# A change to a kernel

A Trainium2 kernel in Tile for eight cores. Each change is traced through the code before it is run; then its result is given, and at the end why.

## The inputs

The reference program's inputs, by name, type and shape, before any split over the cores:

~~~text
x: bfloat16 [1, 256, 512]
ctx_1024: bfloat16 [1, 25088, 512]
L0_xattn_Wq: bfloat16 [128, 512]
L0_xattn_bq: bfloat16 [128]
L0_xattn_Wk: bfloat16 [128, 512]
L0_xattn_bk: bfloat16 [128]
L0_xattn_Wv: bfloat16 [512, 512]
L0_xattn_bv: bfloat16 [512]
L0_attn_w_q: bfloat16 [1024, 512]
L0_attn_w_kv: bfloat16 [128, 512]
L0_attn_w_out: bfloat16 [512, 1024]
L0_attn_ln_g: bfloat16 [512]
L0_attn_ln_b: bfloat16 [512]
L0_attn_lno_g: bfloat16 [512]
L0_attn_lno_b: bfloat16 [512]
L0_ffn_gate_w: bfloat16 [512, 64]
L0_ffn_shared_gate_w: bfloat16 [512, 1]
L0_ffn_shared_gate_up_w: bfloat16 [512, 2048]
L0_ffn_shared_down_w: bfloat16 [1024, 512]
L0_ffn_expert_gate_up_w: bfloat16 [64, 512, 512]
L0_ffn_expert_down_w: bfloat16 [64, 256, 512]
~~~

## The kernel

This version passes the check below.

~~~python
import math
import concourse.bass as bass
from concourse import mybir
from concourse.masks import make_identity
BF = mybir.dt.bfloat16
F32 = mybir.dt.float32
I32 = mybir.dt.int32
ACTF = mybir.ActivationFunctionType
ALU = mybir.AluOpType
ET = mybir.EngineType
AX = mybir.AxisListType
GROUPS = [list(range(8))]
CORES = ("core_a", "core_b", "hbm")
SL = 3136
EPS = 1e-5
CHUNKS = [(0, 256), (256, 256)] + [(512 + 512 * i, 512) for i in range(5)] + [(3072, 64)]
ROUNDS = 2
def input_shard_spec():
    return {
        "ctx_1024": (None, CORES, None),
        "L0_ffn_shared_down_w": (CORES, None),
    }
def kernel(tc, ins, outs):
    nc = tc.nc
    V, S, PE, G, SY = nc.vector, nc.scalar, nc.tensor, nc.gpsimd, nc.sync
    x = ins["x"][0]
    ctx = ins["ctx_1024"][0]
    egw = ins["L0_ffn_expert_gate_up_w"]
    edw = ins["L0_ffn_expert_down_w"]
    def exchange(recv_tile, send_tile, how, pattern, stream):
        with tc.collective(replica_groups=GROUPS, shared_outs=[recv_tile], sems=1, stream=stream) as cc:
            (recv,) = cc.sems
            inc = cc.remote_dma_broadcast_einops(recv_tile, send_tile, remote_sem=recv, **{how: pattern})
            cc.wait_inc(recv, inc, acquire=[recv_tile])
    with (
        tc.manual_schedule(engines={ET.PE, ET.Activation, ET.DVE, ET.SP}),
        tc.sbuf_pool(name="w", bufs=1) as W,
        tc.sbuf_pool(name="t", bufs=1) as T,
    ):
        wrm = W.tile([128, 512], BF, name="wrm")
        V.memset(wrm[:], 0.0)
        xn_ = [W.tile([128, 512], BF, name=f"xn{a}") for a in range(2)]
        for a in range(2):
            SY.dma_start(out=xn_[a][:], in_=x[a * 128 : a * 128 + 128, :])
        wk2 = W.tile([128, 2, 512], BF, name="wk2")
        S.dma_start(out=wk2[:, 0, :], in_=ins["L0_xattn_Wk"][:, :])
        S.dma_start(out=wk2[:, 1, :], in_=ins["L0_xattn_Wq"][:, :])
        dummy = W.tile([128, 2], F32, name="dummy")
        S.activation(dummy[:, 0:1], wrm[:, 0:1], ACTF.Sigmoid)
        rows = W.tile([2, 128], BF, name="rows")
        S.dma_start(out=rows[0:1, :], in_=ins["L0_xattn_bq"][:].rearrange("(o p) -> o p", o=1))
        S.dma_start(out=rows[1:2, :], in_=ins["L0_xattn_bk"][:].rearrange("(o p) -> o p", o=1))
        cT = W.tile([128, 4, SL], BF, name="cT")
        cN = W.tile([128, 25, 512], BF, name="cN")
        def load_t(ci):
            s0, n = CHUNKS[ci]
            SY.dma_start_transpose(out=cT[:, :, s0 : s0 + n], in_=ctx[s0 : s0 + n, :])
        def load_n(ci):
            s0, n = CHUNKS[ci]
            t0, m = s0 // 128, n // 128
            if m:
                SY.dma_start(out=cN[:, t0 : t0 + m, :], in_=ctx[s0 : s0 + m * 128, :].rearrange("(a p) f -> p a f", p=128))
            else:
                SY.dma_start(out=cN[:n, t0, :], in_=ctx[s0 : s0 + n, :])
        load_t(0)
        load_t(1)
        load_n(0)
        load_t(2)
        load_n(1)
        load_n(2)
        for ci in range(3, 6):
            load_t(ci)
            load_n(ci)
        rows2 = W.tile([20, 128], BF, name="rows2")
        for i, nm in enumerate(("ln_g", "ln_b", "lno_g", "lno_b")):
            SY.dma_start(out=rows2[4 * i : 4 * i + 4, :], in_=ins["L0_attn_" + nm][:].rearrange("(o p) -> o p", o=4))
        SY.dma_start(out=rows2[16:20, :], in_=ins["L0_ffn_shared_gate_w"].rearrange("(o p) u -> o (p u)", o=4))
        for ci in range(6, len(CHUNKS)):
            load_t(ci)
            load_n(ci)
        wv2 = W.tile([128, 4, 512], BF, name="wv2")
        SY.dma_start(out=wv2[:], in_=ins["L0_xattn_Wv"].rearrange("(a p) f -> p a f", p=128))
        wkv2 = W.tile([128, 512], BF, name="wkv2")
        SY.dma_start(out=wkv2[:], in_=ins["L0_attn_w_kv"][:, :])
        wvT = W.tile([128, 5, 512], BF, name="wvT")
        bvb = W.tile([128, 512], BF, name="bvb")
        SY.dma_start(out=bvb[:], in_=ins["L0_xattn_bv"][:].partition_broadcast(128))
        pid_sy = SY.partition_id()
        xct = W.tile([128, 128], BF, name="xct")
        for c in range(4):
            SY.dma_start(out=xct[c * 32 : c * 32 + 32, :], in_=x[bass.ds(pid_sy * 32, 32), c * 128 : c * 128 + 128])
        wq2 = W.tile([128, 8, 512], BF, name="wq2")
        wq_src = ins["L0_attn_w_q"].rearrange("(a p) f -> p a f", p=128)
        for a in range(0, 8, 4):
            SY.dma_start(out=wq2[:, a : a + 4, :], in_=wq_src[:, a : a + 4, :])
        gw = W.tile([128, 4, 64], BF, name="gw")
        SY.dma_start(out=gw[:], in_=ins["L0_ffn_gate_w"].rearrange("(k p) e -> p k e", p=128))
        ident = W.tile([128, 128], BF, name="ident")
        make_identity(nc, ident[:])
        nhalf = W.tile([128, 2], F32, name="nhalf")
        G.memset(nhalf[:], -0.5)
        ip = W.tile([128, 1], I32, name="ip")
        G.iota(ip[:], pattern=[[0, 1]], base=0, channel_multiplier=1)
        r8 = W.tile([128, 8], F32, name="r8")
        G.iota(r8[:], pattern=[[1, 8]], base=0, channel_multiplier=0, allow_small_or_imprecise_dtypes=True)
        r256 = W.tile([128, 256], F32, name="r256")
        G.iota(r256[:], pattern=[[1, 256]], base=0, channel_multiplier=0, allow_small_or_imprecise_dtypes=True)
        sel0 = W.tile([16, 4, 4, 32], F32, name="sel0")
        G.iota(sel0[:], pattern=[[4, 4], [1, 4], [0, 32]], base=0, channel_multiplier=-1, allow_small_or_imprecise_dtypes=True)
        zacc = T.tile([128, 2, 256], F32, name="zacc")
        G.memset(zacc[:], 0.0)
        with tc.psum_pool(name="ps1", bufs=1, reuse_waits="tile") as PS:
            def warm(n):
                pw_ = PS.tile([128, 512], F32, name="pw_", tag="warm")
                for _ in range(n):
                    PE.matmul(pw_[:], lhsT=wrm[:, :128], rhs=wrm[:], start=True, stop=True)
            st = T.tile([128, 2, 6], F32, name="st")
            mv = T.tile([128, 2, 2], F32, name="mv")
            rs = [T.tile([128, 1], F32, name=f"rs{a}") for a in range(2)]
            xq = [T.tile([128, 512], BF, name=f"xq{a}") for a in range(2)]
            qnT = [T.tile([128, 4, 128], BF, name=f"qnT{a}") for a in range(2)]
            qpT = T.tile([128, 256], BF, name="qpT")
            vecs = W.tile([128, 8], F32, name="vecs")
            bq, bk = vecs[:, 0:1], vecs[:, 1:2]
            wkqT = [W.tile([128, 4, 128], BF, name=f"wkqT{i}") for i in range(2)]
            wkT, wqT = wkqT
            kps = {}
            def kp_mm(ci):
                s0, n = CHUNKS[ci]
                kp = PS.tile([128, 512], F32, name="kp", tag="kp", bufs=2)
                for k in range(4):
                    PE.matmul(kp[:, :n], lhsT=wkT[:, k, :], rhs=cT[:, k, s0 : s0 + n], start=k == 0, stop=k == 3)
                return kp
            def kp_evac(ci, kp):
                n = CHUNKS[ci][1]
                kpT = T.tile([128, 512], BF, name="kpT", bufs=4)
                if ci < 2:
                    S.activation(kpT[:, :n], kp[:, :n], ACTF.Identity, bias=bk)
                else:
                    V.tensor_scalar(out=kpT[:, :n], in0=kp[:, :n], scalar1=bk, scalar2=None, op0=ALU.add)
                kps[ci] = kpT
            def do_kp(ci):
                kp_evac(ci, kp_mm(ci))
            for a in range(2):
                V.bn_stats(out=st[:, a, :], in_=xn_[a][:])
                V.bn_aggr(out=mv[:, a, :], in_=st[:, a, :])
                V.tensor_scalar(out=rs[a][:], in0=mv[:, a, 1:2], scalar1=EPS, scalar2=None, op0=ALU.add)
                G.tensor_tensor(out=rs[a][:], in0=rs[a][:], in1=nhalf[:, 0:1], op=ALU.pow)
            warm(6)
            def turn_w(i):
                pt = PS.tile([128, 4, 128], BF, name="pt", tag="z", bufs=3)
                for k in range(4):
                    PE.transpose(pt[:, k, :], wk2[:, i, k * 128 : k * 128 + 128], ident[:])
                S.copy(wkqT[i][:], pt[:])
            def scale_x(a):
                V.tensor_scalar(out=xq[a][:], in0=xn_[a][:], scalar1=mv[:, a, 0:1], scalar2=rs[a][:], op0=ALU.subtract, op1=ALU.mult)
            def turn_x(a):
                pt = PS.tile([128, 4, 128], BF, name="pt", tag="z", bufs=3)
                for k in range(4):
                    PE.transpose(pt[:, k, :], xq[a][:, k * 128 : k * 128 + 128], ident[:])
                V.tensor_copy(out=qnT[a][:], in_=pt[:])
            def proj_q(a):
                pq = PS.tile([128, 128], F32, name="pq", tag="z", bufs=3)
                for k in range(4):
                    PE.matmul(pq[:], lhsT=wqT[:, k, :], rhs=qnT[a][:, k, :], start=k == 0, stop=k == 3)
                V.tensor_scalar(out=qpT[:, a * 128 : a * 128 + 128], in0=pq[:], scalar1=bq, scalar2=None, op0=ALU.add)
            turn_w(0)
            scale_x(0)
            scale_x(1)
            kp0 = kp_mm(0)
            turn_w(1)
            turn_x(0)
            prow = PS.tile([128, 16], BF, name="prow", tag="z", bufs=3)
            PE.transpose(prow[:, :2], rows[:, :], ident[:2, :2])
            S.copy(vecs[:, :2], prow[:, :2])
            kp_evac(0, kp0)
            turn_x(1)
            proj_q(0)
            proj_q(1)
            kp_evac(1, kp_mm(1))
            acc = [PS.tile([128, 512], F32, name=f"acc{b}") for b in range(2)]
            sc = 1.0 / math.sqrt(128.0)
            units = []
            for ci, (s0, n) in enumerate(CHUNKS):
                for h in range(0, n, 256):
                    units.append((ci, h, [128, 128] if n - h >= 256 else [n - h]))
            def do_z(u):
                ci, h, tiles = units[u]
                p, nt = tiles[0], len(tiles)
                pz = PS.tile([128, 2, 256], F32, name="pz", tag="z", bufs=3)
                for t in range(nt):
                    PE.matmul(pz[:p, t, :], lhsT=kps[ci][:, h + t * 128 : h + t * 128 + p], rhs=qpT[:], start=True, stop=True)
                z = T.tile([128, 2, 256], BF, name="z", bufs=4)
                S.activation(z[:p, :nt, :], pz[:p, :nt, :], ACTF.Sigmoid, scale=sc)
                return z
            ipf = W.tile([128, 2], F32, name="ipf")
            sgwb = W.tile([128, 4, 128], BF, name="sgwb")
            sel = W.tile([16, 4, 128], BF, name="sel")
            gct = W.tile([128, 4, 128], F32, name="gct")
            blk = W.tile([128, 4, 32], F32, name="blk")
            mask = W.tile([128, 2, 256], BF, name="mask")
            tri = W.tile([64, 64], BF, name="tri")
            jrow = W.tile([64, 8], F32, name="jrow")
            icol = W.tile([64, 1], BF, name="icol")
            ones = W.tile([128, 16], BF, name="ones")
            pidf = W.tile([128, 1], F32, name="pidf")
            pid_g = G.partition_id()
            G.tensor_copy(out=pidf[:], in_=r8[:, bass.ds(pid_g, 1)])
            def consts_a():
                ipm = W.tile([128, 1], I32, name="ipm")
                V.tensor_single_scalar(ipm[:], ip[:], 31, op=ALU.bitwise_and)
                V.tensor_copy(out=ipf[:, 0:1], in_=ipm[:])
                V.tensor_copy(out=ipf[:, 1:2], in_=ip[:])
                V.memset(ones[:], 1.0)
                V.tensor_scalar(
                    out=blk[:],
                    in0=r256[:, 0:32].unsqueeze(1).to_broadcast([128, 4, 32]),
                    scalar1=ipf[:, 0:1],
                    scalar2=1.0 / 512,
                    op0=ALU.is_equal,
                    op1=ALU.mult,
                )
            def consts_b():
                thr = W.tile([128, 1], F32, name="thr")
                V.scalar_tensor_tensor(out=thr[:], in0=pidf[:], scalar=32.0, in1=ipf[:, 0:1], op0=ALU.mult, op1=ALU.add)
                for i in range(2):
                    V.tensor_scalar(out=mask[:, i, :], in0=r256[:], scalar1=thr[:], scalar2=-1e30, op0=ALU.is_gt, op1=ALU.mult)
            def consts_c():
                V.tensor_scalar(out=tri[:], in0=r256[:64, :64], scalar1=ipf[:64, 1:2], scalar2=None, op0=ALU.is_gt)
                V.tensor_scalar(out=jrow[:], in0=r8[:64, :], scalar1=8.0, scalar2=pidf[:64], op0=ALU.mult, op1=ALU.add)
                V.tensor_copy(out=icol[:], in_=ipf[:64, 1:2])
                V.tensor_scalar(out=sel[:], in0=sel0[:].rearrange("p i c t -> p i (c t)"), scalar1=0.0, scalar2=None, op0=ALU.is_equal)
            def consts_d():
                pr2 = PS.tile([128, 20], BF, name="pr2", tag="warm")
                PE.transpose(pr2[:], rows2[:], ident[:20, :20])
                S.copy(sgwb[:], pr2[:, 16:20].unsqueeze(2).to_broadcast([128, 4, 128]))
            def consts_e():
                pgb = PS.tile([128, 4, 128], F32, name="pgb", tag="warm")
                for i in range(4):
                    PE.matmul(pgb[:, i, :], lhsT=sel[:, i, :], rhs=rows2[:16, :], start=True, stop=True)
                S.copy(gct[:], pgb[:])
            consts = {4: consts_a, 5: consts_b, 6: consts_c, 7: consts_d, 8: consts_e}
            z = do_z(0)
            for u, (ci, h, tiles) in enumerate(units):
                if u == 0:
                    do_kp(2)
                if h == 0 and 3 <= ci + 1 < len(CHUNKS):
                    do_kp(ci + 1)
                zn = do_z(u + 1) if u + 1 < len(units) else None
                p, nt = tiles[0], len(tiles)
                for b in range(2):
                    for t in range(nt):
                        ti = (CHUNKS[ci][0] + h) // 128 + t
                        for c in range(2):
                            PE.matmul(
                                acc[b][:, c * 256 : c * 256 + 256],
                                lhsT=cN[:p, ti, (2 * b + c) * 128 : (2 * b + c) * 128 + 128],
                                rhs=z[:p, t, :],
                                start=ti == 0 and c == 0,
                                stop=ti == 24,
                                skip_group_check=True,
                            )
                V.tensor_tensor(out=zacc[:p, :nt, :], in0=zacc[:p, :nt, :], in1=z[:p, :nt, :], op=ALU.add)
                z = zn
                if u in consts:
                    consts[u]()
            a1a = T.tile([128, 8, 2, 32], BF, name="a1a")
            a1b_ = T.tile([128, 4096], BF, name="a1b_", tag="awo")
            a1b = a1b_[:, :768].rearrange("p (s k t) -> p s k t", s=8, k=3)
            V.tensor_tensor(
                out=a1b[:, :, 2, :],
                in0=zacc[:, 0, :].rearrange("p (s t) -> p s t", s=8),
                in1=zacc[:, 1, :].rearrange("p (s t) -> p s t", s=8),
                op=ALU.add,
            )
            S.copy(a1a[:], acc[0][:].rearrange("p (k s t) -> p s k t", k=2, s=8))
            V.tensor_copy(out=a1b[:, :, 0:2, :], in_=acc[1][:].rearrange("p (k s t) -> p s k t", k=2, s=8))
        b1a = T.tile([128, 8, 2, 32], BF, name="b1a")
        exchange(b1a[:], a1a[:], "rearrange", "R p S k t -> S p R k t", "e1a")
        b1b = T.tile([128, 8, 3, 32], BF, name="b1b")
        exchange(b1b[:], a1b, "rearrange", "R p S k t -> S p R k t", "e1b")
        wo2 = T.tile([128, 4, 1024], BF, name="wo2", tag="awo")
        wo_src = ins["L0_attn_w_out"].rearrange("(a p) f -> p a f", p=128)
        for a in range(4):
            SY.dma_start(out=wo2[:, a, :], in_=wo_src[:, a, :])
        kvb = T.tile([128, 1024 + 512], BF, name="kvb", tag="kvb")
        kvm = kvb[:, :64].rearrange("p (t n) -> p t n", t=2)
        def ln_rstd(PS, src, sums, two, meanwhile):
            floor = EPS * EPS if two else EPS
            mul = 1.0 + EPS if two else 1.0
            sq = T.tile([128, 128], F32, name="sq", bufs=2)
            V.tensor_tensor_reduce(out=sq[:], in0=src, in1=src, scale=1.0, scalar=128.0 * floor / mul, op0=ALU.mult, op1=ALU.add, accum_out=sums[:, 1:2])
            ps = PS.tile([128, 2], F32, name="lnps", tag="small", bufs=2)
            PE.matmul(ps[:], lhsT=blk[:].rearrange("p c t -> p (c t)"), rhs=sums[:], start=True, stop=True)
            mean = ps[:, 0:1]
            nv = T.tile([128, 1], F32, name="nv_", bufs=2)
            V.tensor_scalar(out=nv[:], in0=ps[:, 0:1], scalar1=ps[:, 0:1], scalar2=ps[:, 1:2], op0=ALU.mult, op1=ALU.subtract)
            v = T.tile([128, 1], F32, name="v_", bufs=2)
            V.tensor_scalar(out=v[:], in0=nv[:], scalar1=-mul, scalar2=floor, op0=ALU.mult, op1=ALU.max)
            meanwhile(mean)
            r = T.tile([128, 1], F32, name="r_", bufs=2)
            G.tensor_tensor(out=r[:], in0=v[:], in1=nhalf[:, 0:1], op=ALU.pow)
            return r[:]
        with tc.psum_pool(name="ps2", bufs=1, reuse_waits="tile") as PS:
            def wv_t(j, copy):
                tp = PS.tile([128, 2, 512], BF, name="tp", tag="tr", bufs=3)
                for i in range(2):
                    for a in range(4):
                        PE.transpose(tp[:, i, a * 128 : a * 128 + 128], wv2[:, a, (2 * j + i) * 128 : (2 * j + i) * 128 + 128], ident[:])
                copy(wvT[:, 2 * j : 2 * j + 2, :], tp[:])
            wq2T = W.tile([128, 4, 1024], BF, name="wq2T")
            def wq_t(a0, copy):
                tp = PS.tile([128, 4, 256], BF, name="tp", tag="tr", bufs=3)
                for k in range(4):
                    for a in range(2):
                        PE.transpose(tp[:, k, a * 128 : a * 128 + 128], wq2[:, a0 + a, k * 128 : k * 128 + 128], ident[:])
                copy(wq2T[:, :, a0 * 128 : a0 * 128 + 256], tp[:])
            wo2T = W.tile([128, 8, 512], BF, name="wo2T")
            def wo_t(hp, copy):
                tp = PS.tile([128, 2, 512], BF, name="tp", tag="tr", bufs=3)
                for j in range(2):
                    for c in range(4):
                        PE.transpose(tp[:, j, c * 128 : c * 128 + 128], wo2[:, c, (hp + j) * 128 : (hp + j) * 128 + 128], ident[:])
                copy(wo2T[:, hp : hp + 2, :], tp[:])
            wv_t(0, V.tensor_copy)
            wv_t(1, S.copy)
            wkvd = W.tile([128, 4, 2, 2, 64], BF, name="wkvd")
            tk = PS.tile([128, 4, 128], BF, name="tk", tag="tr", bufs=3)
            for k in range(4):
                PE.transpose(tk[:, k, :], wkv2[:, k * 128 : k * 128 + 128], ident[:])
            V.tensor_copy(out=wkvd[:, :, :, 0, :], in_=tk[:].rearrange("p k (t d) -> p k t d", t=2))
            V.tensor_copy(out=wkvd[:, :, :, 1, :], in_=wkvd[:, :, :, 0, :])
            wq_t(0, S.copy)
            tT = T.tile([128, 5, 32], BF, name="tT")
            pra = PS.tile([128, 64], F32, name="pra", tag="small", bufs=2)
            for r in range(8):
                PE.matmul(pra[:], lhsT=ident[:], rhs=b1a[:, r].rearrange("p k t -> p (k t)"), start=r == 0, stop=r == 7)
            V.tensor_copy(out=tT[:, 0:2].rearrange("p k t -> p (k t)"), in_=pra[:])
            prb = PS.tile([128, 96], F32, name="prb", tag="small", bufs=2)
            for r in range(8):
                PE.matmul(prb[:], lhsT=ident[:], rhs=b1b[:, r].rearrange("p k t -> p (k t)"), start=r == 0, stop=r == 7)
            V.tensor_copy(out=tT[:, 2:5].rearrange("p k t -> p (k t)"), in_=prb[:])
            pv = PS.tile([128, 128], F32, name="pv", tag="small", bufs=2)
            for k in range(5):
                for c in range(4):
                    rhs = wvT[:, k, c * 128 : c * 128 + 128] if k < 4 else bvb[:, c * 128 : c * 128 + 128]
                    PE.matmul(pv[c * 32 : c * 32 + 32, :], lhsT=tT[:, k, :], rhs=rhs, start=k == 0, stop=k == 4, tile_position=(0, c * 32), skip_group_check=True)
            x1 = T.tile([128, 128], F32, name="x1")
            sm1 = T.tile([128, 2], F32, name="sm1")
            V.scalar_tensor_tensor(out=x1[:], in0=pv[:], scalar=1.0, in1=xct[:], op0=ALU.mult, op1=ALU.add, accum_out=sm1[:, 0:1])
            xg1 = T.tile([128, 128], F32, name="xg1")
            def center1(mean):
                V.scalar_tensor_tensor(out=xg1[:], in0=x1[:], scalar=mean, in1=gct[:, 0, :], op0=ALU.subtract, op1=ALU.mult)
            psims = [PS.tile([128, 2, 256], F32, name="psim", tag="sim", bufs=3) for _ in range(2)]
            def put_mask(par):
                PE.matmul(psims[par][:].rearrange("p h n -> p (h n)"), lhsT=ident[:], rhs=mask[:].rearrange("p h n -> p (h n)"), start=True, stop=False, skip_group_check=True)
            wq_t(2, S.copy)
            put_mask(0)
            rstd = ln_rstd(PS, x1[:], sm1, True, center1)
            wq_t(4, S.copy)
            put_mask(1)
            wq_t(6, S.copy)
            S.activation(dummy[:, 1:2], nhalf[:, 0:1], ACTF.Exp)
            an = T.tile([128, 128], BF, name="an")
            V.scalar_tensor_tensor(out=an[:], in0=xg1[:], scalar=rstd, in1=gct[:, 1, :], op0=ALU.mult, op1=ALU.add)
            pat = PS.tile([128, 4, 32], BF, name="pat", tag="tr", bufs=3)
            PE.transpose(pat[:].rearrange("p k t -> p (k t)"), an[:], ident[:])
            aT = T.tile([128, 4, 32], BF, name="aT")
            V.tensor_copy(out=aT[:], in_=pat[:])
            pkv = PS.tile([128, 2, 32], F32, name="pkv", tag="small", bufs=2)
            for t in range(2):
                for k in range(4):
                    PE.matmul(pkv[:, t, :], lhsT=wkvd[:, k, t].rearrange("p d e -> p (d e)"), rhs=aT[:, k, :], start=k == 0, stop=k == 3)
            V.tensor_copy(out=kvm, in_=pkv[:])
            kva = T.tile([128, 8, 2, 32], BF, name="kva")
            exchange(kva[:], kvm, "repeat", "R p t n -> S p R t n", "e2")
            sgd = T.tile([128, 1024 + 512], BF, name="sgd", tag="kvb")
            sgu = sgd[:, :1024].rearrange("p (k g i) -> p k g i", k=4, g=2)
            sdn = sgd[:, 1024:]
            SY.dma_start(out=sdn, in_=ins["L0_ffn_shared_down_w"][:, :])
            sg_src = ins["L0_ffn_shared_gate_up_w"].rearrange("(k p) (g i) -> p k g i", p=128, g=2)
            for gi in range(2):
                SY.dma_start(out=sgu[:, :, gi, :], in_=sg_src[:, :, gi, bass.ds(pid_sy * 128, 128)])
            pq2 = PS.tile([128, 8, 32], F32, name="pq2", tag="small", bufs=2)
            for hp in range(8):
                for k in range(4):
                    PE.matmul(pq2[:, hp, :], lhsT=wq2T[:, k, hp * 128 : hp * 128 + 128], rhs=aT[:, k, :], start=k == 0, stop=k == 3)
            q2T = T.tile([128, 8, 32], BF, name="q2T")
            S.copy(q2T[:], pq2[:])
            wo_t(0, V.tensor_copy)
            wo_t(2, V.tensor_copy)
            x1b = T.tile([128, 128], F32, name="x1b")
            V.tensor_tensor(out=x1b[:], in0=x1[:], in1=gct[:, 3, :], op=ALU.add)
            vT = T.tile([64, 8, 32], BF, name="vT")
            S.copy(vT[:], kva[:64, :, 1, :])
            pm = T.tile([128, 4, 256], BF, name="pm")
            mx = T.tile([128, 4], F32, name="mx")
            nm = T.tile([128, 4], F32, name="nm")
            sm = T.tile([128, 4], F32, name="sm")
            rc = T.tile([128, 4], F32, name="rc")
            pn = T.tile([128, 4, 256], BF, name="pn")
            for par in range(2):
                b0 = par * 64
                for half in range(2):
                    PE.matmul(
                        psims[par][:, half, :],
                        lhsT=q2T[b0 : b0 + 64, half * 4 : half * 4 + 4, :].rearrange("p h t -> p (h t)"),
                        rhs=kva[b0 : b0 + 64, :, 0, :],
                        start=False,
                        stop=half == 1,
                        skip_group_check=True,
                    )
            v2 = T.tile([128, 2, 64], BF, name="v2")
            pvt = PS.tile([128, 2, 64], BF, name="pvt", tag="tr", bufs=3)
            for j in range(2):
                PE.transpose(pvt[:, j, :], vT[:, 4 * j : 4 * j + 4, :].rearrange("p r t -> p (r t)"), ident[:64, :64])
            for par in range(2):
                g2 = slice(2 * par, 2 * par + 2)
                V.reduce_max(out=mx[:, g2], in_=psims[par][:], axis=AX.X)
                V.tensor_scalar(out=nm[:, g2], in0=mx[:, g2], scalar1=-1.0 / 64, scalar2=None, op0=ALU.mult)
                for g in (2 * par, 2 * par + 1):
                    S.activation(pm[:, g, :], psims[par][:, g % 2, :], ACTF.Exp, bias=nm[:, g : g + 1], scale=1.0 / 64, accum_out=sm[:, g : g + 1])
            S.copy(v2[:], pvt[:])
            wo_t(4, S.copy)
            wo_t(6, S.copy)
            pT = [T.tile([128, 2, 256], BF, name=f"pT{par}") for par in range(2)]
            ppts = []
            for par in range(2):
                ppt = PS.tile([128, 2, 2, 128], BF, name="ppt", tag="sim", bufs=3)
                V.reciprocal(out=rc[:, 2 * par : 2 * par + 2], in_=sm[:, 2 * par : 2 * par + 2])
                for g in (2 * par, 2 * par + 1):
                    V.tensor_scalar(out=pn[:, g, :], in0=pm[:, g, :], scalar1=rc[:, g : g + 1], scalar2=None, op0=ALU.mult)
                    for j in range(2):
                        PE.transpose(ppt[:, j, g % 2, :], pn[:, g, j * 128 : j * 128 + 128], ident[:])
                ppts.append(ppt)
            for par in range(2):
                V.tensor_copy(out=pT[par][:], in_=ppts[par][:].rearrange("p j h r -> p j (h r)"))
            po0 = PS.tile([128, 256], F32, name="po0", tag="sim", bufs=3)
            for par in range(2):
                for j in range(2):
                    PE.matmul(po0[par * 64 : par * 64 + 64, :], lhsT=v2[:, j, :], rhs=pT[par][:, j, :], start=j == 0, stop=j == 1)
            oT = T.tile([128, 8, 32], BF, name="oT")
            V.tensor_copy(out=oT[:].rearrange("p h t -> p (h t)"), in_=po0[:])
            pa = PS.tile([128, 4, 32], F32, name="pa", tag="small", bufs=2)
            for c in range(4):
                for hp in range(8):
                    PE.matmul(pa[:, c, :], lhsT=wo2T[:, hp, c * 128 : c * 128 + 128], rhs=oT[:, hp, :], start=hp == 0, stop=hp == 7)
            at = T.tile([128, 128], BF, name="at")
            V.tensor_copy(out=at[:], in_=pa[:].rearrange("p c t -> p (c t)"))
            pat2 = PS.tile([128, 128], BF, name="pat2", tag="tr", bufs=3)
            PE.transpose(pat2[:], at[:], ident[:])
            ao = T.tile([128, 128], F32, name="ao")
            sm2 = T.tile([128, 2], F32, name="sm2")
            V.tensor_scalar(out=ao[:], in0=pat2[:], scalar1=1.0, scalar2=0.0, op0=ALU.mult, op1=ALU.add, accum_out=sm2[:, 0:1])
            x2 = T.tile([128, 128], F32, name="x2")
            xg = T.tile([128, 128], F32, name="xg")
            sm3 = T.tile([128, 2], F32, name="sm3")
            def center2(mean):
                V.scalar_tensor_tensor(out=xg[:], in0=ao[:], scalar=mean, in1=gct[:, 2, :], op0=ALU.subtract, op1=ALU.mult)
            rstd = ln_rstd(PS, ao[:], sm2, False, center2)
            V.scalar_tensor_tensor(out=x2[:], in0=xg[:], scalar=rstd, in1=x1b[:], op0=ALU.mult, op1=ALU.add, accum_out=sm3[:, 0:1])
            xc = T.tile([128, 128], F32, name="xc")
            xcb = T.tile([128, 128], BF, name="xcb")
            hc_ = T.tile([128, 4, 32], BF, name="hc_")
            def turn(src, dst):
                pht = PS.tile([128, 128], BF, name="pht", tag="tr", bufs=3)
                PE.transpose(pht[:], src[:], ident[:])
                V.tensor_copy(out=dst[:].rearrange("p k t -> p (k t)"), in_=pht[:])
            def center3(mean):
                V.tensor_scalar(out=xcb[:], in0=x2[:], scalar1=mean, scalar2=None, op0=ALU.subtract)
                V.tensor_scalar(out=xc[:], in0=x2[:], scalar1=mean, scalar2=None, op0=ALU.subtract)
            rstd = ln_rstd(PS, x2[:], sm3, False, center3)
            turn(xcb, hc_)
            plc = PS.tile([32, 64], F32, name="plc", tag="small", bufs=2)
            for k in range(4):
                PE.matmul(plc[:], lhsT=hc_[:, k, :], rhs=gw[:, k, :], start=k == 0, stop=k == 3)
            hn = T.tile([128, 128], BF, name="hn")
            V.tensor_scalar(out=hn[:], in0=xc[:], scalar1=rstd, scalar2=None, op0=ALU.mult)
            m8 = T.tile([32, 8], F32, name="m8")
            V.max(out=m8[:], in_=plc[:])
            mk = T.tile([32, 64], BF, name="mk")
            V.tensor_scalar(out=mk[:], in0=plc[:], scalar1=m8[:, 7:8], scalar2=None, op0=ALU.is_ge)
            hm = T.tile([128, 4, 32], BF, name="hm")
            turn(hn, hm)
            pn_ = PS.tile([64, 16], F32, name="pn_", tag="small", bufs=2)
            PE.matmul(pn_[:], lhsT=mk[:], rhs=ones[:32, :], start=True, stop=True)
            cm = T.tile([64, 16], BF, name="cm")
            V.tensor_copy(out=cm[:], in_=pn_[:])
            ca = T.tile([64, 8, 16], BF, name="ca")
            exchange(ca[:], cm[:], "repeat", "R p o -> S p R o", "e3c")
            hT = T.tile([128, 8, 4, 32], BF, name="hT")
            exchange(hT[:], hm[:], "repeat", "R p k t -> S p R k t", "e3")
            pl = PS.tile([32, 64], F32, name="pl", tag="small", bufs=2)
            for k in range(4):
                PE.matmul(pl[:], lhsT=hm[:, k, :], rhs=gw[:, k, :], start=k == 0, stop=k == 3)
            mxl = T.tile([32, 1], F32, name="mxl")
            V.reduce_max(out=mxl[:], in_=pl[:], axis=AX.X)
            nm8 = T.tile([32, 1], F32, name="nm8")
            V.tensor_scalar(out=nm8[:], in0=mxl[:], scalar1=-1.0, scalar2=None, op0=ALU.mult)
            ex = T.tile([32, 64], F32, name="ex")
            S.activation(ex[:], pl[:], ACTF.Exp, bias=nm8[:])
            em = T.tile([32, 64], F32, name="em")
            ws = T.tile([32, 1], F32, name="ws")
            V.scalar_tensor_tensor(out=em[:], in0=ex[:], scalar=1.0, in1=mk[:], op0=ALU.mult, op1=ALU.mult, accum_out=ws[:])
            wr = T.tile([32, 1], F32, name="wr")
            V.reciprocal(out=wr[:], in_=ws[:])
            wt = T.tile([32, 64], BF, name="wt")
            V.tensor_scalar(out=wt[:], in0=em[:], scalar1=wr[:], scalar2=None, op0=ALU.mult)
            pwt = PS.tile([64, 32], BF, name="pwt", tag="tr", bufs=3)
            PE.transpose(pwt[:], wt[:], ident[:32, :32])
            wm = T.tile([64, 32], BF, name="wm")
            V.tensor_copy(out=wm[:], in_=pwt[:])
            wT = T.tile([64, 8, 32], BF, name="wT")
            exchange(wT[:], wm[:], "repeat", "R p t -> S p R t", "e3w")
        with tc.psum_pool(name="ps3", bufs=1, reuse_waits="tile") as PS:
            def hc(k):
                return hT[:, :, k, :]
            def gate_up(lhs, tag):
                p = PS.tile([128, 256], F32, name=tag, tag=tag, bufs=2)
                for k in range(4):
                    PE.matmul(p[:], lhsT=lhs(k), rhs=hc(k), start=k == 0, stop=k == 3)
                return p
            sg_g = gate_up(lambda k: sgu[:, k, 0, :], "ga")
            cs = T.tile([64, 1], F32, name="cs")
            V.reduce_max(out=cs[:], in_=ca[:, :, 0], axis=AX.X)
            on = T.tile([64, 1], BF, name="on")
            V.tensor_scalar(out=on[:], in0=cs[:], scalar1=0.0, scalar2=None, op0=ALU.is_gt)
            pc = PS.tile([64, 16], F32, name="pc", tag="wb", bufs=2)
            PE.matmul(pc[:, 1:2], lhsT=tri[:], rhs=on[:], start=True, stop=True)
            PE.matmul(pc[0:1, 10:11], lhsT=on[:], rhs=ones[:64, 0:1], start=True, stop=True)
            rank = T.tile([64, 1], F32, name="rank")
            V.tensor_copy(out=rank[:], in_=pc[:, 1:2])
            oh = T.tile([64, 8], BF, name="oh")
            V.scalar_tensor_tensor(out=oh[:], in0=jrow[:], scalar=rank[:], in1=on[:, 0:1].to_broadcast([64, 8]), op0=ALU.is_equal, op1=ALU.mult)
            PE.matmul(pc[0:1, 2:10], lhsT=icol[:], rhs=oh[:], start=True, stop=True)
            idx = T.tile([1, 9], I32, name="idx")
            V.tensor_copy(out=idx[:], in_=pc[0:1, 2:11])
            sg_u = gate_up(lambda k: sgu[:, k, 1, :], "ua")
            eg = [W.tile([128, 4, 512], BF, name=f"eg{j}") for j in range(ROUNDS)]
            ed = [W.tile([128, 2, 512], BF, name=f"ed{j}") for j in range(ROUNDS)]
            def load_experts(js, parts):
                es = []
                for j in js:
                    e = SY.value_load(idx[0:1, j : j + 1], min_val=0, max_val=63)
                    es.append((j, e))
                    src = egw[bass.ds(e, 1), :, :].rearrange("o (k p) f -> p (o k) f", p=128)
                    n = 4 // parts
                    for i in range(parts):
                        SY.dma_start(out=eg[j % ROUNDS][:, i * n : i * n + n, :], in_=src[:, i * n : i * n + n, :])
                    parts = 1
                for j, e in es:
                    SY.dma_start(out=ed[j % ROUNDS][:], in_=edw[bass.ds(e, 1), :, :].rearrange("o (k p) f -> p (o k) f", p=128))
            load_experts(range(ROUNDS), 2)
            yac = [PS.tile([128, 512], F32, name=f"yac{b}") for b in range(2)]
            def down(wsel, act, first=False, last=False):
                for c in range(4):
                    PE.matmul(
                        yac[c // 2][:, (c % 2) * 256 : (c % 2) * 256 + 256],
                        lhsT=wsel[:, c * 128 : c * 128 + 128],
                        rhs=act[:],
                        start=first and c % 2 == 0,
                        stop=last,
                        skip_group_check=True,
                    )
            def glu(pg, pu, wbc):
                th = T.tile([128, 256], BF, name="th", bufs=3)
                S.activation(th[:], pg[:], ACTF.Tanh, scale=0.5)
                t1 = T.tile([128, 256], BF, name="t1", bufs=3)
                V.scalar_tensor_tensor(out=t1[:], in0=th[:], scalar=1.0, in1=pg[:], op0=ALU.add, op1=ALU.mult)
                t2 = T.tile([128, 256], BF, name="t2", bufs=3)
                V.scalar_tensor_tensor(out=t2[:], in0=pu[:], scalar=0.5, in1=wbc[:], op0=ALU.mult, op1=ALU.mult)
                act = T.tile([128, 256], BF, name="act", bufs=5)
                V.tensor_tensor(out=act[:], in0=t1[:], in1=t2[:], op=ALU.mult)
                return act
            psg = PS.tile([128, 256], F32, name="psg", tag="wb", bufs=2)
            for k in range(4):
                PE.matmul(psg[:], lhsT=sgwb[:, k, :], rhs=hc(k), start=k == 0, stop=k == 3)
            sth = T.tile([128, 256], F32, name="sth")
            S.activation(sth[:], psg[:], ACTF.Tanh, scale=0.5)
            swb = T.tile([128, 256], BF, name="swb")
            V.tensor_scalar(out=swb[:], in0=sth[:], scalar1=0.5, scalar2=0.5, op0=ALU.mult, op1=ALU.add)
            act = glu(sg_g, sg_u, swb)
            wbs = {}
            def weights(j):
                pw = PS.tile([128, 256], F32, name="pw", tag="wb", bufs=2)
                PE.matmul(pw[:], lhsT=oh[:, j : j + 1].to_broadcast([64, 128]), rhs=wT[:].rearrange("e r t -> e (r t)"), start=True, stop=True)
                wb = T.tile([128, 256], BF, name="wb", bufs=ROUNDS)
                S.copy(wb[:], pw[:])
                wbs[j] = wb
            for j in range(ROUNDS):
                weights(j)
            down(sdn, act, first=True)
            def experts(js):
                pend = []
                for j in js:
                    for ic in range(2):
                        pg = gate_up(lambda k: eg[j % ROUNDS][:, k, ic * 128 : ic * 128 + 128], "ga")
                        pu = gate_up(lambda k: eg[j % ROUNDS][:, k, 256 + ic * 128 : 256 + ic * 128 + 128], "ua")
                        pend.append((ed[j % ROUNDS][:, ic, :], glu(pg, pu, wbs[j])))
                for p in pend:
                    down(*p, last=p is pend[-1])
            experts(range(ROUNDS))
            n_on = nc.values_load(idx[0:1, 8:9], min_val=0, max_val=64)
            def more(j):
                with tc.If(n_on > 8 * j):
                    load_experts([j], 1)
                    weights(j)
                    experts([j])
                    if j < 7:
                        more(j + 1)
            more(ROUNDS)
            a4 = [T.tile([128, 8, 2, 32], BF, name=f"a4{b}") for b in range(2)]
            V.tensor_copy(out=a4[0][:], in_=yac[0][:].rearrange("p (k s t) -> p s k t", k=2, s=8))
            S.copy(a4[1][:], yac[1][:].rearrange("p (k s t) -> p s k t", k=2, s=8))
        b4 = T.tile([128, 8, 4, 32], BF, name="b4")
        with tc.collective(replica_groups=GROUPS, shared_outs=[b4[:]], sems=1, stream="e4") as cc:
            (recv,) = cc.sems
            inc = 0
            for b in range(2):
                inc += cc.remote_dma_broadcast_einops(b4[:, :, 2 * b : 2 * b + 2, :], a4[b][:], remote_sem=recv, rearrange="R p S k t -> S p R k t")
            cc.wait_inc(recv, inc, acquire=[b4[:]])
        with tc.psum_pool(name="ps4", bufs=1, reuse_waits="tile") as PS:
            pf = PS.tile([128, 128], F32, name="pf")
            om = T.tile([128, 128], BF, name="om")
            for r in range(8):
                PE.matmul(pf[:], lhsT=b4[:, r].rearrange("p k t -> p (k t)"), rhs=ident[:], start=r == 0, stop=r == 7)
            V.tensor_tensor(out=om[:], in0=pf[:], in1=x2[:], op=ALU.add)
        oa = T.tile([128, 8, 128], BF, name="oa")
        exchange(oa[:], om[:], "repeat", "R p f -> S p R f", "e5")
        dst = outs[0][0].rearrange("(r t) (c f) -> c t r f", t=32, c=4)
        for c in range(4):
            (SY if c % 2 == 0 else S).dma_start(out=dst[c], in_=oa[c * 32 : c * 32 + 32])
~~~

## The check

Each version is built for the chip and then run in the instruction-level simulator with its race detector on. The run must end, and the outputs must be finite and agree with the reference within bounds. A version can fail by a data race, a semaphore race, a deadlock, NaN or inf, wrong values, a read of memory that it has not written, or a refusal by the build. The simulator fills memory that was never written with NaN and refuses most reads of bytes that still belong to an earlier tile. Tile gives a tile its slot at its first write; tiles of one tag take their slots in the order in which the code first writes them, while other ready work may be reordered; a deadlock over slots is found when the kernel is built. The race detector takes semaphore waits and drains, with what follows from them, as order. Queue order serves between TensorE's matmuls and transposes, except in the row-tile case below; on another engine it does not order a compute instruction's write after an earlier compute instruction's read, whatever the distance. It also counts as data races, when nothing orders them, two engines on one PSUM bank and 32-partition quadrant, reads included; two matmuls from different row tiles of one tiling mode into one bank and quadrant; and two Pool instructions in which different Q7 cores both read or both write the same 16 partitions, the cores being counted from each operand's start partition. A wait on an engine's compute instruction covers its earlier compute instructions. Most reads of SBUF or PSUM bytes last written under another tensor's name are refused, padding included.

## Change 1, to the kernel above

~~~diff
--- before.py
+++ after.py
@@ -27,10 +27,10 @@
     ctx = ins["ctx_1024"][0]
     egw = ins["L0_ffn_expert_gate_up_w"]
     edw = ins["L0_ffn_expert_down_w"]
-    def exchange(recv_tile, send_tile, how, pattern, stream):
+    def exchange(recv_tile, send_tile, how, pattern, stream, sizes=None):
         with tc.collective(replica_groups=GROUPS, shared_outs=[recv_tile], sems=1, stream=stream) as cc:
             (recv,) = cc.sems
-            inc = cc.remote_dma_broadcast_einops(recv_tile, send_tile, remote_sem=recv, **{how: pattern})
+            inc = cc.remote_dma_broadcast_einops(recv_tile, send_tile, remote_sem=recv, sizes=sizes, **{how: pattern})
             cc.wait_inc(recv, inc, acquire=[recv_tile])
     with (
         tc.manual_schedule(engines={ET.PE, ET.Activation, ET.DVE, ET.SP}),
@@ -146,7 +146,7 @@
                 V.bn_aggr(out=mv[:, a, :], in_=st[:, a, :])
                 V.tensor_scalar(out=rs[a][:], in0=mv[:, a, 1:2], scalar1=EPS, scalar2=None, op0=ALU.add)
                 G.tensor_tensor(out=rs[a][:], in0=rs[a][:], in1=nhalf[:, 0:1], op=ALU.pow)
-            warm(6)
+            warm(9)
             def turn_w(i):
                 pt = PS.tile([128, 4, 128], BF, name="pt", tag="z", bufs=3)
                 for k in range(4):
@@ -167,14 +167,13 @@
             turn_w(0)
             scale_x(0)
             scale_x(1)
-            kp0 = kp_mm(0)
             turn_w(1)
             turn_x(0)
             prow = PS.tile([128, 16], BF, name="prow", tag="z", bufs=3)
             PE.transpose(prow[:, :2], rows[:, :], ident[:2, :2])
             S.copy(vecs[:, :2], prow[:, :2])
-            kp_evac(0, kp0)
             turn_x(1)
+            kp_evac(0, kp_mm(0))
             proj_q(0)
             proj_q(1)
             kp_evac(1, kp_mm(1))
@@ -316,12 +315,14 @@
                         PE.transpose(tp[:, k, a * 128 : a * 128 + 128], wq2[:, a0 + a, k * 128 : k * 128 + 128], ident[:])
                 copy(wq2T[:, :, a0 * 128 : a0 * 128 + 256], tp[:])
             wo2T = W.tile([128, 8, 512], BF, name="wo2T")
-            def wo_t(hp, copy):
+            def wo_mm(hp):
                 tp = PS.tile([128, 2, 512], BF, name="tp", tag="tr", bufs=3)
                 for j in range(2):
                     for c in range(4):
                         PE.transpose(tp[:, j, c * 128 : c * 128 + 128], wo2[:, c, (hp + j) * 128 : (hp + j) * 128 + 128], ident[:])
-                copy(wo2T[:, hp : hp + 2, :], tp[:])
+                return tp
+            def wo_t(hp, copy):
+                copy(wo2T[:, hp : hp + 2, :], wo_mm(hp)[:])
             wv_t(0, V.tensor_copy)
             wv_t(1, S.copy)
             wkvd = W.tile([128, 4, 2, 2, 64], BF, name="wkvd")
@@ -388,9 +389,8 @@
             q2T = T.tile([128, 8, 32], BF, name="q2T")
             S.copy(q2T[:], pq2[:])
             wo_t(0, V.tensor_copy)
-            wo_t(2, V.tensor_copy)
             x1b = T.tile([128, 128], F32, name="x1b")
-            V.tensor_tensor(out=x1b[:], in0=x1[:], in1=gct[:, 3, :], op=ALU.add)
+            G.tensor_tensor(out=x1b[:], in0=x1[:], in1=gct[:, 3, :], op=ALU.add)
             vT = T.tile([64, 8, 32], BF, name="vT")
             S.copy(vT[:], kva[:64, :, 1, :])
             pm = T.tile([128, 4, 256], BF, name="pm")
@@ -421,8 +421,8 @@
                 for g in (2 * par, 2 * par + 1):
                     S.activation(pm[:, g, :], psims[par][:, g % 2, :], ACTF.Exp, bias=nm[:, g : g + 1], scale=1.0 / 64, accum_out=sm[:, g : g + 1])
             S.copy(v2[:], pvt[:])
+            wo_t(2, S.copy)
             wo_t(4, S.copy)
-            wo_t(6, S.copy)
             pT = [T.tile([128, 2, 256], BF, name=f"pT{par}") for par in range(2)]
             ppts = []
             for par in range(2):
@@ -433,8 +433,10 @@
                     for j in range(2):
                         PE.transpose(ppt[:, j, g % 2, :], pn[:, g, j * 128 : j * 128 + 128], ident[:])
                 ppts.append(ppt)
+            tpl = wo_mm(6)
             for par in range(2):
                 V.tensor_copy(out=pT[par][:], in_=ppts[par][:].rearrange("p j h r -> p j (h r)"))
+            V.tensor_copy(out=wo2T[:, 6:8, :], in_=tpl[:])
             po0 = PS.tile([128, 256], F32, name="po0", tag="sim", bufs=3)
             for par in range(2):
                 for j in range(2):
@@ -480,14 +482,14 @@
             V.max(out=m8[:], in_=plc[:])
             mk = T.tile([32, 64], BF, name="mk")
             V.tensor_scalar(out=mk[:], in0=plc[:], scalar1=m8[:, 7:8], scalar2=None, op0=ALU.is_ge)
-            hm = T.tile([128, 4, 32], BF, name="hm")
-            turn(hn, hm)
             pn_ = PS.tile([64, 16], F32, name="pn_", tag="small", bufs=2)
             PE.matmul(pn_[:], lhsT=mk[:], rhs=ones[:32, :], start=True, stop=True)
             cm = T.tile([64, 16], BF, name="cm")
             V.tensor_copy(out=cm[:], in_=pn_[:])
             ca = T.tile([64, 8, 16], BF, name="ca")
             exchange(ca[:], cm[:], "repeat", "R p o -> S p R o", "e3c")
+            hm = T.tile([128, 4, 32], BF, name="hm")
+            turn(hn, hm)
             hT = T.tile([128, 8, 4, 32], BF, name="hT")
             exchange(hT[:], hm[:], "repeat", "R p k t -> S p R k t", "e3")
             pl = PS.tile([32, 64], F32, name="pl", tag="small", bufs=2)
@@ -499,19 +501,6 @@
             V.tensor_scalar(out=nm8[:], in0=mxl[:], scalar1=-1.0, scalar2=None, op0=ALU.mult)
             ex = T.tile([32, 64], F32, name="ex")
             S.activation(ex[:], pl[:], ACTF.Exp, bias=nm8[:])
-            em = T.tile([32, 64], F32, name="em")
-            ws = T.tile([32, 1], F32, name="ws")
-            V.scalar_tensor_tensor(out=em[:], in0=ex[:], scalar=1.0, in1=mk[:], op0=ALU.mult, op1=ALU.mult, accum_out=ws[:])
-            wr = T.tile([32, 1], F32, name="wr")
-            V.reciprocal(out=wr[:], in_=ws[:])
-            wt = T.tile([32, 64], BF, name="wt")
-            V.tensor_scalar(out=wt[:], in0=em[:], scalar1=wr[:], scalar2=None, op0=ALU.mult)
-            pwt = PS.tile([64, 32], BF, name="pwt", tag="tr", bufs=3)
-            PE.transpose(pwt[:], wt[:], ident[:32, :32])
-            wm = T.tile([64, 32], BF, name="wm")
-            V.tensor_copy(out=wm[:], in_=pwt[:])
-            wT = T.tile([64, 8, 32], BF, name="wT")
-            exchange(wT[:], wm[:], "repeat", "R p t -> S p R t", "e3w")
         with tc.psum_pool(name="ps3", bufs=1, reuse_waits="tile") as PS:
             def hc(k):
                 return hT[:, :, k, :]
@@ -520,7 +509,6 @@
                 for k in range(4):
                     PE.matmul(p[:], lhsT=lhs(k), rhs=hc(k), start=k == 0, stop=k == 3)
                 return p
-            sg_g = gate_up(lambda k: sgu[:, k, 0, :], "ga")
             cs = T.tile([64, 1], F32, name="cs")
             V.reduce_max(out=cs[:], in_=ca[:, :, 0], axis=AX.X)
             on = T.tile([64, 1], BF, name="on")
@@ -535,6 +523,20 @@
             PE.matmul(pc[0:1, 2:10], lhsT=icol[:], rhs=oh[:], start=True, stop=True)
             idx = T.tile([1, 9], I32, name="idx")
             V.tensor_copy(out=idx[:], in_=pc[0:1, 2:11])
+            em = T.tile([32, 64], F32, name="em")
+            ws = T.tile([32, 1], F32, name="ws")
+            V.scalar_tensor_tensor(out=em[:], in0=ex[:], scalar=1.0, in1=mk[:], op0=ALU.mult, op1=ALU.mult, accum_out=ws[:])
+            wr = T.tile([32, 1], F32, name="wr")
+            V.reciprocal(out=wr[:], in_=ws[:])
+            wt = T.tile([32, 64], BF, name="wt")
+            V.tensor_scalar(out=wt[:], in0=em[:], scalar1=wr[:], scalar2=None, op0=ALU.mult)
+            pwt = PS.tile([64, 32], BF, name="pwt", tag="wb", bufs=2)
+            PE.transpose(pwt[:], wt[:], ident[:32, :32])
+            wm = T.tile([64, 32], BF, name="wm")
+            V.tensor_copy(out=wm[:], in_=pwt[:])
+            wT = T.tile([64, 8, 32], BF, name="wT")
+            exchange(wT[:], wm[:], "repeat", "R p t -> S p R t", "e3w")
+            sg_g = gate_up(lambda k: sgu[:, k, 0, :], "ga")
             sg_u = gate_up(lambda k: sgu[:, k, 1, :], "ua")
             eg = [W.tile([128, 4, 512], BF, name=f"eg{j}") for j in range(ROUNDS)]
             ed = [W.tile([128, 2, 512], BF, name=f"ed{j}") for j in range(ROUNDS)]
@@ -599,8 +601,10 @@
                         pend.append((ed[j % ROUNDS][:, ic, :], glu(pg, pu, wbs[j])))
                 for p in pend:
                     down(*p, last=p is pend[-1])
-            experts(range(ROUNDS))
-            n_on = nc.values_load(idx[0:1, 8:9], min_val=0, max_val=64)
+            a4 = [T.tile([128, 8, 2, 32], BF, name=f"a4{b}") for b in range(2)]
+            def collect():
+                S.copy(a4[0][:], yac[0][:].rearrange("p (k s t) -> p s k t", k=2, s=8))
+                V.tensor_copy(out=a4[1][:], in_=yac[1][:].rearrange("p (k s t) -> p s k t", k=2, s=8))
             def more(j):
                 with tc.If(n_on > 8 * j):
                     load_experts([j], 1)
@@ -608,10 +612,14 @@
                     experts([j])
                     if j < 7:
                         more(j + 1)
-            more(ROUNDS)
-            a4 = [T.tile([128, 8, 2, 32], BF, name=f"a4{b}") for b in range(2)]
-            V.tensor_copy(out=a4[0][:], in_=yac[0][:].rearrange("p (k s t) -> p s k t", k=2, s=8))
-            S.copy(a4[1][:], yac[1][:].rearrange("p (k s t) -> p s k t", k=2, s=8))
+            n_on = nc.values_load(idx[0:1, 8:9], min_val=0, max_val=64)
+            with tc.If(n_on > 8 * ROUNDS) as some:
+                experts(range(ROUNDS))
+                more(ROUNDS)
+                collect()
+            with some.Else():
+                experts(range(ROUNDS))
+                collect()
         b4 = T.tile([128, 8, 4, 32], BF, name="b4")
         with tc.collective(replica_groups=GROUPS, shared_outs=[b4[:]], sems=1, stream="e4") as cc:
             (recv,) = cc.sems
@@ -625,8 +633,6 @@
             for r in range(8):
                 PE.matmul(pf[:], lhsT=b4[:, r].rearrange("p k t -> p (k t)"), rhs=ident[:], start=r == 0, stop=r == 7)
             V.tensor_tensor(out=om[:], in0=pf[:], in1=x2[:], op=ALU.add)
-        oa = T.tile([128, 8, 128], BF, name="oa")
-        exchange(oa[:], om[:], "repeat", "R p f -> S p R f", "e5")
-        dst = outs[0][0].rearrange("(r t) (c f) -> c t r f", t=32, c=4)
-        for c in range(4):
-            (SY if c % 2 == 0 else S).dma_start(out=dst[c], in_=oa[c * 32 : c * 32 + 32])
+        oa = nc.dram_tensor("oa", [256, 512], BF)
+        exchange(oa[:, :], om[:], "repeat", "R (c t) f -> S (R t) (c f)", "e5", sizes={"c": 4})
+        SY.dma_start(out=outs[0][0], in_=oa[:, :])
~~~

### Trace

1. Hunks, in order.
 - `exchange` gains `sizes=None`, passed to its broadcast.
 - `warm(6)` becomes `warm(9)`: tag `warm`, one bank.
 - `kp_mm(0)` moves after `turn_x(1)`: tags `kp`, `z`.
 - `wo_t` is split into `wo_mm` and a copy: tag `tr`, `wo2T`.
 - `x1b` moves to GpSimd.
 - `wo_t(2)` moves to ScalarE after `v2`; `wo_mm(6)` goes after the `ppt` loop, with its copy on VectorE.
 - `hm` is made after exchange `e3c`.
 - The chain from `em` to exchange `e3w` moves from `ps2` to `ps3`, with `pwt` under tag `wb`; `sg_g` moves after it.
 - `a4` is declared earlier and written by `collect`, once under `If` and once under `Else`. `experts(range(ROUNDS))` is likewise traced twice.
 - `oa` becomes a DRAM tensor [256, 512], copied by one SY DMA to the output.

2. Is `kp_evac(0, ...)` still fed? `wkT` is written by `turn_w(0)`, and `bk` by `S.copy(vecs[:, :2], prow[:, :2])`, both earlier in the code. Tag `z` with 3 slots sees pt(w0), pt(w1), pt(x0), prow, pt(x1), pq, pq. A fourth tile needs a slot that an earlier copy frees: `S.copy(wkqT[0])` serves prow, `S.copy(wkqT[1])` serves pt(x1), and pq needs the copy to `qnT[0]`. Every one of these copies precedes the tile named with it. Tag `kp` holds two tiles, kp0 and kp1, and kp2 waits on kp0's ScalarE evacuation, also earlier. The extra three warm matmuls go to the same tile, on the same engine.

3. Does the `tr` rotation hold? In order: tp(0), then pvt, tp(2), tp(4), tp(6), pat2. With 3 slots tp(4) needs tp(0)'s VectorE copy, and tp(6) needs `S.copy(v2[:], pvt[:])`. Both come earlier in their queues. pat2 needs `wo_t(2, S.copy)`. The write ranges of `wo2T` are 0:2, 2:4, 4:6 and 6:8, all before the `pa` matmuls, so the weights are complete. A tile of [128, 2, 512] bf16 is 2048 bytes, one bank, and no two live tiles share it.

4. Is `G.tensor_tensor` for `x1b` legal? `x1`, `gct` and `x1b` are all SBUF fp32 of 128 partitions; the PSUM ban on GpSimd does not touch it. Both inputs start at partition 0, so each Q7 core reads and writes its own 16 partitions. The later read of `x1b` on VectorE is a tracked dependency.

5. `hm` after `e3c`: `turn(hn, hm)` needs `hn`, made before, and a `tr` slot freed by `turn(xcb, hc_)` or an earlier copy. `cm` needs only `pn_`. All cores run the same order, so no core withholds `e3c` pending another's `hm`. The `small` tag goes plc, pn_, pl: pl reuses plc's slot, whose last readers are `V.max` and the `mk` line, both earlier.

6. The `em` chain in `ps3`: `ex` and `mk` are SBUF tiles of `T`, written in `ps2`. `pl` is read by `mxl` and `ex` before that pool closes. The banks of `ps3` are ga 2, ua 2, wb 2, yac0 and yac1, which makes 8. The `wb` order is pc, pwt, psg, pw(0), pw(1). psg waits for pc, last read by the copy into `idx`, which is earlier. pw(0) waits for `wm`'s copy, and pw(1) for `sth`. `pwt` is a [64, 32] bf16 transpose with even runs, so its elements land in place. `wT` is acquired by the exchange before `weights` reads it.

7. The output: `om` is (c t)=4*32 partitions by f=128; `S (R t) (c f)` gives 8*32=256 rows and 4*128=512 columns, matching `oa`. `c` is fixed by `sizes`. `cc.wait_inc(recv, inc, acquire=[recv_tile])` stands before the SY copy. The bodies of the einops call, and its handling of a DRAM receiver, are left out.

8. Next, the branches. `some.Else()` directly follows its `If`. `n_on` is loaded before `more` is called. `yac` is started by `down(sdn, act, first=True)` outside, so either branch accumulates onto it. `a4` is a fresh tile written in both branches, and each branch writes it whole.

9. Are pool slots sound across both branches? The tags `th`, `t1`, `t2`, `ga`, `ua` are filled and drained within each `experts` call. `act` has 5 slots: the shared one plus four; the shared one is last read by `down(sdn, ...)` before the `If`. These close.

10. The tag `wb` in pool `T` differs. `wb = T.tile([128, 256], BF, name="wb", bufs=ROUNDS)` gives 2 slots. `for j in range(ROUNDS): weights(j)` fills both, with wbs[0] and wbs[1], before the `If`. Under `If`, `experts(range(ROUNDS))` reads them; then `more(2)` calls `weights(2)`, whose `S.copy(wb[:], pw[:])` is the first write of a third `wb` and needs a slot.

11. When is wbs[0] released? A tile's release depends on all of its accessors. Before the change those ended with `experts(range(ROUNDS))`, ahead of `more(ROUNDS)`, so `weights(2)` found slot 0 free. Now the traced accessors also include `glu(pg, pu, wbs[j])` for j = 0 and 1 inside `with some.Else():`, which is traced after the whole `If` body. wbs[0] and wbs[1] therefore both stay live until the Else.

12. Could the Else reads be scheduled first? An `If` block is one discrete unit that nothing outside enters, and the Else follows it. So `weights(2)` waits for a slot that stays held until the Else reads, and the Else cannot be placed until the If body, containing `weights(2)`, is placed. Both slots are in the same state, so no other choice exists. The count of 2 against 3 simultaneously live tiles is fixed at build, independent of `n_on`.

13. Could exclusivity of the branches rescue it, with releases counted per branch? No printed line shows such handling.

14. `eg` and `ed` do not share this: they are fixed tiles rewritten in place, and `load_experts([2], 1)` overwrites eg[0] after the If-side reads. The Else reads take the preloaded data since the If body did not run there.

15. Weighing: the only fault found is the slot cycle on `wb`. It is met while the kernel is built, before any run, and on every schedule. The DRAM receiver in step 7 is the next riskiest place, covered by the acquire line. The forecast is a build-time deadlock over slots, with some doubt about per-branch release.

Verdict before the run: it deadlocks (chance of passing: 23 in 100).

### Result

The version deadlocked.

~~~text
concourse.bass_interp.DeadlockException: Deadlock detected!
Tile wb_1173 (needed by I-1159, BassTileConditionalBlock from kernel.py::609) is waiting for a slot of tag 'wb' (without tag= or offset=, a tile's tag is its name) of pool 't' (bufs=2); all of that tag's slots are held by wb_1044, wb_1048.
If the tiles on a line above must be live at the same time, raise bufs= for their tag or give some of them another tag.
Core 0, ins I-1519, InstTensorCopy from kernel.py::606 deadlocked waiting for instruction I-1336, InstMatmult from kernel.py::559 to complete in instruction I-1519
Core 0, ins I-1519, InstTensorCopy from kernel.py::606 deadlocked waiting for instruction I-1215, InstMatmult from kernel.py::559 to complete in instruction I-1519
Core 0, ins I-1519, InstTensorCopy from kernel.py::606 deadlocked waiting 
~~~

## Trying a fix

Steps 10 to 12 name this cycle: wb_1044 and wb_1048 are `wbs[0]` and `wbs[1]`, held for the Else; wb_1173 is the `wb` of `weights(2)`, needed by block I-1159, the `If` in `more`. Doubling `bufs` restores two rotating slots. The message is cut.

~~~diff
--- before.py
+++ after.py
@@ -587,5 +587,5 @@
                 pw = PS.tile([128, 256], F32, name="pw", tag="wb", bufs=2)
                 PE.matmul(pw[:], lhsT=oh[:, j : j + 1].to_broadcast([64, 128]), rhs=wT[:].rearrange("e r t -> e (r t)"), start=True, stop=True)
-                wb = T.tile([128, 256], BF, name="wb", bufs=ROUNDS)
+                wb = T.tile([128, 256], BF, name="wb", bufs=2 * ROUNDS)
                 S.copy(wb[:], pw[:])
                 wbs[j] = wb
~~~

Two slots stay with `wbs[0]` and `wbs[1]` until the Else; the other two rotate through `weights(2)` to `weights(7)`, each tile's reads preceding its slot's next write, as in the passing kernel. The two added slots cost 1024 bytes per partition, with ample SBUF left. The other glu tags drain within each `experts` call. The remaining doubt is a fault hidden behind the build, above all the DRAM receiver `oa`. Chance of passing: 77 in 100.

The patched version deadlocked.

~~~text
concourse.bass_interp.DeadlockException: Deadlock detected!
Tile wb_1173 (needed by I-1159, BassTileConditionalBlock from kernel.py::609) is waiting for a slot of tag 'wb' (without tag= or offset=, a tile's tag is its name) of pool 't' (bufs=4); only 2 of that tag's slots are held (by wb_1044, wb_1048), but this control-flow block can't start until as many are free as its body uses.
If the tiles on a line above must be live at the same time, raise bufs= for their tag or give some of them another tag.
Core 0, ins I-1519, InstTensorCopy from kernel.py::606 deadlocked waiting for instruction I-1336, InstMatmult from kernel.py::559 to complete in instruction I-1519
Core 0, ins I-1519, InstTensorCopy from kernel.py::606 deadlocked waiting for instruction I-1215, InstMatmult from kernel.py::559 to complete in instruction I-1519
[cut]
~~~

### A second try, on top of the first

The run shows that the cause held but the patch fell short: only wb_1044 and wb_1048 are held of four slots, yet block I-1159, the `If` in `more`, waits for as many free as its body uses. That body calls `weights` for j = 2 to 7, six `wb` tiles, which likely spread over all four slots, and two are pinned until the Else. In the passing kernel both of two slots were free at that point. The message is cut. A repair can give the branch a set of slots that nothing outside holds. A tag of its own for j >= `ROUNDS`, with two slots, does so however the body's use is counted; eight slots of one tag would rest on that count. The other rotating tags in `experts` and `weights` hold nothing outside across the arms.

~~~diff
--- before.py
+++ after.py
@@ -587,5 +587,5 @@
                 pw = PS.tile([128, 256], F32, name="pw", tag="wb", bufs=2)
                 PE.matmul(pw[:], lhsT=oh[:, j : j + 1].to_broadcast([64, 128]), rhs=wT[:].rearrange("e r t -> e (r t)"), start=True, stop=True)
-                wb = T.tile([128, 256], BF, name="wb", bufs=2 * ROUNDS)
+                wb = T.tile([128, 256], BF, name="wb", tag="wb" if j < ROUNDS else "wbm", bufs=ROUNDS)
                 S.copy(wb[:], pw[:])
                 wbs[j] = wb
~~~

`wbs[0]` and `wbs[1]` keep tag `wb`, and `weights(2)` to `weights(7)` rotate in the two slots of `wbm`, all free when the block starts, as both slots of `wb` were in the passing kernel. The space is that of the first try, four slots of 512 bytes per partition. What remains is a fault hidden until now: `a4` first written inside an arm, or the DRAM receiver `oa`. Neither shows a fault in the printed lines. Chance of passing: 78 in 100.

The patched version passed the check.

The pass confirms that the branch's later rounds can start with slots that nothing outside holds; the patched version was not run on a chip. It cures the fault for the check, adds no order and keeps the change, giving up two more 512-byte slots per partition. The first try's "the other two rotate" was false: the block wanted more than the two free. The second try's spread over four slots stays a guess about left-out lines.

## Why change 1 failed

The rule that decides the case is that a tile made before an `If` and read inside it keeps its slot until the whole `If` with its `Else` ends, though only one arm runs. It is inferred from the readers that the code traces and borne out by the message's list of holders. The first try adds a second rule, drawn from its message: a control-flow block starts only when as many slots of a tag are free as its body uses for the tiles made inside it.

In the passing kernel `experts(range(ROUNDS))` was traced once, ahead of `more(ROUNDS)`, so the preloaded tiles were released before the block began.

On a chip. The build stops while the instructions are being ordered, so no program exists and nothing reaches a chip.

The trace in hindsight. The forecast was right. Steps 10 to 12 decided it and hold. The result settles the doubt of step 13: exclusive arms do not release a tile separately. Step 12 counts live tiles; the first try shows that the count alone is not enough, since the block also waits for the slots that its body uses. Step 7 rested on the left-out body of the einops call, whose transfer the failing builds did not run. The patched version keeps those lines and passes the check, which bears the step out there.

To carry over. When an `Else`, or code after the block, reads rotating tiles that were made before the `If`, count those tiles as live through the whole `If` body, and check that the body still finds free as many slots of their tag as it uses; a tag of its own for the tiles made inside gives it that.
